# A change to a kernel

A Trainium2 kernel in Tile for eight cores. Each change is traced through the code before it is run; then its result is given, and at the end why.

## The inputs

From the reference program:

~~~python
kernel_name = 'mk_sandwich_d1_jaxref_r4_d6cbc8'
~~~

The reference program's inputs, by name, type and shape, before any split over the cores:

~~~text
L0_attn_x: bfloat16 [4, 1024, 256]
L0_attn_W_in: bfloat16 [512, 256]
L0_attn_conv_w: bfloat16 [256, 3]
L0_attn_W_x: bfloat16 [96, 256]
L0_attn_W_dt: bfloat16 [256, 64]
L0_attn_b_dt: bfloat16 [256]
L0_attn_A_log: bfloat16 [256, 16]
L0_attn_D_param: bfloat16 [256]
L0_attn_W_C: bfloat16 [256, 16]
L0_attn_W_out: bfloat16 [256, 256]
L0_ffn_gate_w: bfloat16 [8, 256]
L0_ffn_W1: bfloat16 [8, 256, 1024]
L0_ffn_b1: bfloat16 [8, 1024]
L0_ffn_W2: bfloat16 [8, 1024, 256]
L0_ffn_b2: bfloat16 [8, 256]
L0_ffn_sW1: bfloat16 [256, 1024]
L0_ffn_sb1: bfloat16 [1024]
L0_ffn_sW2: bfloat16 [1024, 256]
L0_ffn_sb2: bfloat16 [256]
~~~

## The kernel

This version passes the check below.

~~~python
from concourse import mybir
import concourse.bass as bass
from concourse.replica_groups import get_hbm_peer, logical_to_physical_core_id
from concourse.kernels.custom_comms.operand import get_peer_info
from concourse.libnrt import PhysicalAddress
F32 = mybir.dt.float32
BF = mybir.dt.bfloat16
ALU = mybir.AluOpType
AF = mybir.ActivationFunctionType
POOL = mybir.EngineType.Pool
T, D, N, R, H, F, E = 1024, 256, 16, 64, 256, 1024, 8
L = 512
NCH = T // L
HL = L // 2
TB = HL // 128
C = 96
EPS = 1e-5
DTEPS = 1e-5
def input_shard_spec():
    return {
        "L0_attn_x": (("core_a", "core_b"), None, None),
        "L0_attn_W_dt": ("hbm", None),
        "L0_attn_b_dt": ("hbm",),
        "L0_attn_A_log": ("hbm", None),
        "L0_attn_D_param": ("hbm",),
        "L0_attn_W_C": ("hbm", None),
    }
def rank_pa(arm, r):
    base = arm.logical - arm.logical % 8
    phys = logical_to_physical_core_id(base + r, arm.node_id_4)
    return PhysicalAddress.from_phys(phys % 128, node_id=arm.node_id_4)
def kernel(tc, ins, outs):
    nc = tc.nc
    from contextlib import ExitStack
    with ExitStack() as ctx:
        _body(ctx, tc, nc, ins, outs)
def _body(ctx, tc, nc, ins, outs):
    I = lambda n: ins["L0_attn_" + n]
    G = lambda n: ins["L0_ffn_" + n]
    V, S, P_, PE = nc.vector, nc.scalar, nc.gpsimd, nc.tensor
    cst = ctx.enter_context(tc.sbuf_pool(name="cst", bufs=1))
    drm = ctx.enter_context(tc.tile_pool(name="drm", bufs=1, space=bass.MemoryType.DRAM))
    wk = ctx.enter_context(tc.sbuf_pool(name="wk", bufs=2))
    ps = ctx.enter_context(tc.psum_pool(name="ps", bufs=1))
    def psum(tag, shape, dt=F32):
        return ps.tile(shape, dt, name=tag, tag=tag, bufs={"w": 4, "bx": 2, "ss": 1, "acc": 1}[tag])
    spid = nc.sync.partition_id()
    sh = spid % 2
    ah = nc.scalar.partition_id() % 2
    ph = nc.tensor.partition_id() % 2
    x = I("x")[0]
    xt = cst.tile([128, 8, D], BF, name="xt")
    xv = x.rearrange("(j p) d -> p j d", p=128)
    nc.sync.dma_start(out=xt[:, 0:5], in_=xv[:, 0:5])
    win = cst.tile([128, 4, D], BF, name="win")
    Win = I("W_in")
    cw = cst.tile([128, 2, 3], BF, name="cw")
    wxd = cst.tile([64, D], BF, name="wxd")
    wxb = cst.tile([16, D], BF, name="wxb")
    wxc = cst.tile([16, D], BF, name="wxc")
    wdt = cst.tile([128, R], BF, name="wdt")
    wc = cst.tile([128, N], BF, name="wc")
    vec = cst.tile([128, 2], BF, name="vec")
    alog = cst.tile([128, N], BF, name="alog")
    gw = cst.tile([8, H], BF, name="gw")
    nc.scalar.dma_start(out=wdt[:], in_=I("W_dt")[:, :])
    nc.scalar.dma_start(out=wc[:], in_=I("W_C")[:, :])
    nc.scalar.dma_start(out=gw[:], in_=G("gate_w")[:, :])
    nc.scalar.dma_start(out=alog[:], in_=I("A_log")[:, :])
    nc.sync.dma_start(out=cw[:, 0], in_=I("conv_w")[bass.ds(sh * 128, 128), :])
    nc.sync.dma_start(out=cw[:, 1], in_=I("conv_w")[bass.ds(128 - sh * 128, 128), :])
    nc.sync.dma_start(out=win[:, 0], in_=Win[bass.ds(sh * 128, 128), :])
    nc.sync.dma_start(out=win[:, 1], in_=Win[bass.ds(128 - sh * 128, 128), :])
    for t_, a, b in ((wxd, 0, 64), (wxc, 80, 96), (wxb, 64, 80)):
        nc.scalar.dma_start(out=t_[:, 0:128], in_=I("W_x")[a:b, bass.ds(ah * 128, 128)])
        nc.scalar.dma_start(out=t_[:, 128:256], in_=I("W_x")[a:b, bass.ds(128 - ah * 128, 128)])
    nc.sync.dma_start(out=xt[:, 5:8], in_=xv[:, 5:8])
    with nc.allow_non_contiguous_dma(reason="per-partition vectors"):
        nc.sync.dma_start(out=vec[:, 0:1], in_=I("b_dt")[:].rearrange("(p o) -> p o", o=1))
        nc.sync.dma_start(out=vec[:, 1:2], in_=I("D_param")[:].rearrange("(p o) -> p o", o=1))
    nc.sync.dma_start(out=win[:, 2:4], in_=Win[256:512, :].rearrange("(k p) d -> p k d", p=128))
    wout = cst.tile([128, 2, D], BF, name="wout")
    wo = I("W_out").rearrange("(k p) d -> p k d", p=128)
    nc.sync.dma_start(out=wout[:, :, 0:128], in_=wo[:, :, bass.ds(sh * 128, 128)])
    nc.sync.dma_start(out=wout[:, :, 128:256], in_=wo[:, :, bass.ds(128 - sh * 128, 128)])
    xres = cst.tile([128, NCH, TB, D], BF, name="xres")
    for c in range(NCH):
        nc.sync.dma_start(
            out=xres[:, c],
            in_=x[bass.ds(sh * HL + c * L, HL), :].rearrange("(j p) d -> p j d", p=128))
    yr = cst.tile([128, NCH, HL], BF, name="yr")
    big = drm.tile([8, NCH, 128, TB, D], BF, name="big")
    for q in range(8):
        nc.scalar.dma_start(out=big[q].rearrange("c p j d -> (c p j) d"), in_=x[0:512, :])
    b1 = cst.tile([8, E, 128], BF, name="b1")
    nc.sync.dma_start(out=b1[:], in_=G("b1").rearrange("e (k f) -> k e f", k=8))
    sb1 = cst.tile([8, 128], BF, name="sb1")
    nc.sync.dma_start(out=sb1[:], in_=G("sb1").rearrange("(k f) -> k f", k=8))
    b2 = cst.tile([8, H], BF, name="b2")
    nc.sync.dma_start(out=b2[0:8], in_=G("b2")[:, :])
    sb2 = cst.tile([1, H], BF, name="sb2")
    nc.sync.dma_start(out=sb2[:], in_=G("sb2").rearrange("(o f) -> o f", o=1))
    sw1 = cst.tile([128, 2, F], BF, name="sw1")
    nc.sync.dma_start(out=sw1[:], in_=G("sW1").rearrange("(k p) f -> p k f", p=128))
    sw2 = cst.tile([128, 8, H], BF, name="sw2")
    nc.sync.dma_start(out=sw2[:], in_=G("sW2").rearrange("(k p) f -> p k f", p=128))
    w1 = cst.tile([128, E, 2, F], BF, name="w1")
    w2 = cst.tile([128, E, 8, H], BF, name="w2")
    for e in range(E):
        nc.sync.dma_start(out=w1[:, e], in_=G("W1")[e].rearrange("(k p) f -> p k f", p=128))
        nc.sync.dma_start(out=w2[:, e], in_=G("W2")[e].rearrange("(k p) f -> p k f", p=128))
    warm = cst.tile([128, 512], BF, name="warm")
    V.memset(warm[:], 0.5)
    wps = psum("acc", [128, 512])
    for i in range(14):
        PE.matmul(wps[:], warm[:, 0:128], warm[:], start=True, stop=True)
    ident = cst.tile([128, 128], BF, name="ident")
    P_.memset(ident[:], 1.0)
    P_.affine_select(out=ident[:], in_=ident[:], compare_op=ALU.is_equal, fill=0.0, base=0,
                     pattern=[[-1, 128]], channel_multiplier=1)
    xnT = cst.tile([128, 2, T + 2], BF, name="xnT")
    P_.memset(xnT[:, :, 0:1], 0.0)
    P_.memset(xnT[:, :, T + 1:T + 2], 0.0)
    mhalf = cst.tile([128, 8], F32, name="mhalf")
    P_.memset(mhalf[:], -0.5)
    mv = cst.tile([128, 8, 2], F32, name="mv")
    rs = cst.tile([128, 8], F32, name="rs")
    def ln_stats(in_ap, mv_ap):
        st = wk.tile([128, 6], F32, name="st", tag="st", bufs=8)
        V.bn_stats(out=st[:], in_=in_ap)
        V.bn_aggr(out=mv_ap, in_=st[:])
    def rstd(out_ap, var_ap, eps=EPS):
        w = out_ap.shape[1]
        ve = wk.tile([128, 8], F32, name="ve", tag="ve", bufs=4)
        P_.tensor_scalar(out=ve[:, 0:w], in0=var_ap, scalar1=eps, scalar2=None, op0=ALU.add)
        P_.tensor_tensor(out=out_ap, in0=ve[:, 0:w], in1=mhalf[:, 0:w], op=ALU.pow)
    cwf = cst.tile([128, 2, 3], F32, name="cwf")
    dg = cst.tile([128, 2, 3, 128], BF, name="dg")
    wcv = cst.tile([128, 2, 2, 3, 128], BF, name="wcv")
    xn = cst.tile([128, 8, D], BF, name="xn")
    def attn_norm(lo_, hi_):
        for j in range(lo_, hi_):
            ln_stats(xt[:, j], mv[:, j])
        rstd(rs[:, lo_:hi_], mv[:, lo_:hi_, 1])
    def attn_xn(lo_, hi_):
        for j in range(lo_, hi_):
            V.tensor_scalar(out=xn[:, j], in0=xt[:, j], scalar1=mv[:, j, 0:1], scalar2=rs[:, j:j + 1],
                            op0=ALU.subtract, op1=ALU.mult)
        j = lo_
        while j < hi_:
            w = min(2, hi_ - j)
            pt = psum("w", [128, 2, 256])
            for hb in range(2):
                for i in range(w):
                    PE.matmul(pt[:, hb, i * 128:(i + 1) * 128], xn[:, j + i, hb * 128:(hb + 1) * 128], ident[:],
                              start=True, stop=True)
            S.copy(xnT[:, :, 1 + j * 128:1 + (j + w) * 128], pt[:, :, 0:w * 128])
            j += w
    attn_norm(0, 5)
    V.tensor_copy(cwf[:], cw[:])
    for k in range(2):
        for j in range(3):
            V.tensor_scalar(out=dg[:, k, j], in0=ident[:], scalar1=cwf[:, k, j:j + 1], scalar2=None, op0=ALU.mult)
    for k in range(2):
        for hb in range(2):
            pt = psum("w", [128, 512])
            PE.matmul(pt[:, 0:384], win[:, k, hb * 128:(hb + 1) * 128], dg[:, k], start=True, stop=True)
            S.copy(wcv[:, hb, k], pt[:, 0:384].rearrange("p (j e) -> p j e", j=3))
    attn_xn(0, 5)
    ptw = psum("w", [128, 512])
    PE.matmul(ptw[0:64, 0:128], wdt[:], ident[:], start=True, stop=True)
    PE.matmul(ptw[0:16, 128:256], wc[:], ident[:], start=True, stop=True)
    PE.matmul(ptw[:, 256:272], wxb[:, 0:128], ident[0:16, 0:16], start=True, stop=True)
    PE.matmul(ptw[:, 272:288], wxb[:, 128:256], ident[0:16, 0:16], start=True, stop=True)
    PE.matmul(ptw[:, 288:296], gw[:, 0:128], ident[0:8, 0:8], start=True, stop=True)
    PE.matmul(ptw[:, 296:304], gw[:, 128:256], ident[0:8, 0:8], start=True, stop=True)
    wdtT = cst.tile([64, 128], BF, name="wdtT")
    V.tensor_copy(wdtT[:], ptw[0:64, 0:128])
    wcT = cst.tile([16, 128], BF, name="wcT")
    V.tensor_copy(wcT[:], ptw[0:16, 128:256])
    wbg = cst.tile([128, 48], BF, name="wbg")
    V.tensor_copy(wbg[:], ptw[:, 256:304])
    wbT = wbg[:, 0:32].rearrange("p (k n) -> p k n", k=2)
    gT = wbg[:, 32:48].rearrange("p (k n) -> p k n", k=2)
    ptw = psum("w", [128, 512])
    for k in range(2):
        PE.matmul(ptw[:, k * 256:k * 256 + 128], wxd[:, k * 128:(k + 1) * 128], wdtT[:], start=True, stop=True)
        PE.matmul(ptw[:, k * 256 + 128:k * 256 + 256], wxc[:, k * 128:(k + 1) * 128], wcT[:], start=True, stop=True)
    wdc = cst.tile([128, 2, 2, 128], BF, name="wdc")
    V.tensor_copy(wdc[:], ptw[:].rearrange("p (k j d) -> p k j d", k=2, j=2))
    vecf = cst.tile([128, 2], F32, name="vecf")
    V.tensor_copy(vecf[:], vec[:])
    xs = cst.tile([128, 2, T], BF, name="xs")
    sp = cst.tile([128, T], F32, name="sp")
    sz = cst.tile([128, NCH, TB, D], BF, name="sz")
    wzT = cst.tile([128, 2, D], BF, name="wzT")
    woT = cst.tile([128, 2, D], BF, name="woT")
    def xs_chunk(c):
        for k in range(2):
            pt = psum("w", [128, 512])
            i = 0
            for hb in range(2):
                for j in range(3):
                    PE.matmul(pt[:], wcv[:, hb, k, j], xnT[:, hb, c * L + j:c * L + j + L],
                              start=i == 0, stop=i == 5)
                    i += 1
            S.activation(xs[:, k, c * L:(c + 1) * L], pt[:], AF.Silu)
    def dt_chunk(c):
        pt = psum("w", [128, 512])
        for k in range(2):
            PE.matmul(pt[:], wdc[:, k, 0], xs[:, k, c * L:(c + 1) * L], start=k == 0, stop=k == 1)
        S.activation(sp[:, c * L:(c + 1) * L], pt[:], AF.Softplus, bias=vecf[:, 0:1])
    def tr_weight(src, dst):
        pt = psum("w", [128, 512])
        for hb in range(2):
            for k in range(2):
                PE.matmul(pt[:, hb * 256 + k * 128:hb * 256 + (k + 1) * 128], src(k, hb), ident[:], start=True, stop=True)
        S.copy(dst[:], pt[:].rearrange("p (h e) -> p h e", h=2))
    def z_chunk(c):
        pt = psum("w", [128, 512])
        for tb in range(TB):
            for hb in range(2):
                PE.matmul(pt[:, tb * 256:(tb + 1) * 256],
                          xnT[:, hb, bass.ds(ph * HL + (1 + c * L + tb * 128), 128)],
                          wzT[:, hb], start=hb == 0, stop=hb == 1)
        S.activation(sz[:, c], pt[:].rearrange("p (j d) -> p j d", j=TB), AF.Silu)
    xs_chunk(0)
    dt_chunk(0)
    na = cst.tile([128, N], F32, name="na")
    S.activation(na[:], alog[:], AF.Exp)
    V.tensor_scalar(out=na[:], in0=na[:], scalar1=-1.0, scalar2=None, op0=ALU.mult)
    nab = cst.tile([128, N], F32, name="nab")
    V.tensor_scalar(out=nab[:], in0=na[:], scalar1=DTEPS, scalar2=None, op0=ALU.mult)
    def late_pre():
        attn_norm(5, 8)
        attn_xn(5, 8)
        xs_chunk(1)
        tr_weight(lambda k, hb: win[:, 2 + k, hb * 128:(hb + 1) * 128], wzT)
        tr_weight(lambda k, hb: wout[:, k, hb * 128:(hb + 1) * 128], woT)
        for c in range(NCH):
            z_chunk(c)
        dt_chunk(1)
    tri = cst.tile([128, 128], BF, name="tri")
    P_.memset(tri[:], 1.0)
    P_.affine_select(out=tri[:], in_=tri[:], compare_op=ALU.is_gt, fill=0.0, base=0,
                     pattern=[[1, 128]], channel_multiplier=-1)
    ones = cst.tile([128, 128], BF, name="ones")
    P_.memset(ones[:], 1.0)
    io = cst.tile([128, C], F32, name="io")
    P_.iota(io[:], [[1, C]], base=0, channel_multiplier=0, allow_small_or_imprecise_dtypes=True)
    iob = cst.tile([128, C], BF, name="iob")
    P_.tensor_copy(iob[:], io[:])
    sl = cst.tile([128, N], BF, name="sl")
    cc = ctx.enter_context(tc.collective(replica_groups=[list(range(8))], shared_outs=[yr[:], big[:]], sems=2 * NCH))
    out_v = outs[0].rearrange("b (c h j p) d -> p b h c j d", c=NCH, h=2, p=128)
    Ans = {}
    def exps(c):
        for n in range(N):
            An = Ans[c, n] = wk.tile([128, L], F32, name="An", tag="An", bufs=16)
            S.activation(An[:], sp[:, c * L:(c + 1) * L], AF.Exp, bias=nab[:, n:n + 1], scale=na[:, n:n + 1])
    def scan_chunk(c):
        cs = slice(c * L, (c + 1) * L)
        u = wk.tile([128, L], BF, name="u", tag="u", bufs=2)
        V.scalar_tensor_tensor(out=u[:], in0=sp[:, cs], scalar=DTEPS, in1=xs[:, 0, cs], op0=ALU.add, op1=ALU.mult)
        pt = psum("w", [128, 512])
        for q in range(L // 128):
            PE.matmul(pt[:, q * 128:(q + 1) * 128], u[:, q * 128:(q + 1) * 128], ident[:], start=True, stop=True)
        uT = wk.tile([128, L // 128, 128], BF, name="uT", tag="uT", bufs=2)
        V.tensor_copy(uT[:], pt[:].rearrange("p (q d) -> p q d", d=128))
        pt = psum("w", [128, 512])
        for q in range(L // 128):
            for k in range(2):
                PE.matmul(pt[:, q * 16:(q + 1) * 16], xs[:, k, c * L + q * 128:c * L + (q + 1) * 128], wbT[:, k],
                          start=k == 0, stop=k == 1)
        bt = wk.tile([128, L // 128, N], BF, name="bt", tag="bt", bufs=2)
        S.copy(bt[:], pt[:, 0:(L // 128) * 16].rearrange("p (q n) -> p q n", n=N))
        ss = psum("ss", [128, L])
        if c == 0:
            exps(0)
        for n in range(N):
            if c == 0 and n == 6:
                late_pre()
            An = Ans[c, n]
            dgb = wk.tile([128, L // 128, 128], BF, name="dgb", tag="dgb", bufs=4)
            P_.affine_select(out=dgb[:], in_=bt[:, :, n:n + 1].to_broadcast([128, L // 128, 128]),
                             compare_op=ALU.is_equal, fill=0.0, base=0,
                             pattern=[[0, L // 128], [-1, 128]], channel_multiplier=1)
            bx = psum("bx", [128, L])
            for q in range(L // 128):
                PE.matmul(bx[:, q * 128:(q + 1) * 128], uT[:, q], dgb[:, q], start=True, stop=True)
            sn = wk.tile([128, L], BF, name="sn", tag="sn", bufs=3)
            V.tensor_tensor_scan(out=sn[:], data0=An[:], data1=bx[:],
                                 initial=0.0 if c == 0 else sl[:, n:n + 1], op0=ALU.mult, op1=ALU.add)
            if c + 1 < NCH:
                P_.tensor_copy(sl[:, n:n + 1], sn[:, L - 1:L])
            PE.matmul(ss[:], ident[:], sn[:], start=n == 0, stop=n == N - 1)
        if c == 0:
            exps(1)
        pt = psum("w", [128, 512])
        for k in range(2):
            PE.matmul(pt[:], wdc[:, k, 1], xs[:, k, cs], start=k == 0, stop=k == 1)
        cb = wk.tile([128, L], BF, name="cb", tag="cb", bufs=2)
        S.copy(cb[:], pt[:])
        t1 = wk.tile([128, L], F32, name="t1", tag="t1", bufs=1)
        V.tensor_tensor(out=t1[:], in0=ss[:], in1=cb[:], op=ALU.mult)
        y = wk.tile([128, L], BF, name="y", tag="y", bufs=2)
        V.scalar_tensor_tensor(out=y[:], in0=xs[:, 0, cs], scalar=vecf[:, 1:2], in1=t1[:], op0=ALU.mult, op1=ALU.add)
        return y
    def route(c, y):
        x1 = wk.tile([128, TB, H], F32, name="x1", tag="x1", bufs=2)
        hi = wk.tile([128, TB, H], BF, name="hi", tag="hi", bufs=2)
        lo = wk.tile([128, TB, H], BF, name="lo", tag="lo", bufs=2)
        gt = wk.tile([128, TB, H], F32, name="gt", tag="ftmp", bufs=2)
        mv1 = wk.tile([128, 2, TB, 2], F32, name="mv1", tag="mv1", bufs=2)
        rs1 = wk.tile([128, 2, TB], F32, name="rs1", tag="rs1", bufs=2)
        pt = psum("w", [128, 512])
        for tb in range(TB):
            PE.matmul(pt[:, tb * 256:(tb + 1) * 256], y[:, bass.ds(ph * HL + tb * 128, 128)], woT[:, 0], start=True, stop=False)
            PE.matmul(pt[:, tb * 256:(tb + 1) * 256], yr[:, c, tb * 128:(tb + 1) * 128], woT[:, 1], start=False, stop=True)
        V.tensor_tensor(out=gt[:], in0=pt[:].rearrange("p (j d) -> p j d", j=TB), in1=sz[:, c], op=ALU.mult)
        for tb in range(TB):
            ln_stats(gt[:, tb], mv1[:, 0, tb])
        rstd(rs1[:, 0], mv1[:, 0, :, 1])
        for tb in range(TB):
            V.tensor_scalar(out=gt[:, tb], in0=gt[:, tb], scalar1=mv1[:, 0, tb, 0:1], scalar2=rs1[:, 0, tb:tb + 1],
                            op0=ALU.subtract, op1=ALU.mult)
        V.tensor_tensor(out=x1[:], in0=gt[:], in1=xres[:, c], op=ALU.add)
        for tb in range(TB):
            ln_stats(x1[:, tb], mv1[:, 1, tb])
        rstd(rs1[:, 1], mv1[:, 1, :, 1])
        xf = wk.tile([128, TB, H], F32, name="xf", tag="ftmp", bufs=2)
        for tb in range(TB):
            V.tensor_scalar(out=xf[:, tb], in0=x1[:, tb], scalar1=mv1[:, 1, tb, 0:1], scalar2=rs1[:, 1, tb:tb + 1],
                            op0=ALU.subtract, op1=ALU.mult)
        V.tensor_copy(hi[:], xf[:])
        V.tensor_tensor(out=lo[:], in0=xf[:], in1=hi[:], op=ALU.subtract)
        hT = wk.tile([128, 2, HL], BF, name="hT", tag="hT", bufs=2)
        lT = wk.tile([128, 2, HL], BF, name="lT", tag="lT", bufs=2)
        for src, dst in ((hi, hT), (lo, lT)):
            pt = psum("w", [128, 512])
            for hb in range(2):
                for tb in range(TB):
                    o = hb * HL + tb * 128
                    PE.matmul(pt[:, o:o + 128], src[:, tb, hb * 128:(hb + 1) * 128], ident[:], start=True, stop=True)
            S.copy(dst[:], pt[:].rearrange("p (k t) -> p k t", k=2))
        pl = psum("w", [128, 512])
        for tb in range(TB):
            i = 0
            for src in (hT, lT):
                for hb in range(2):
                    PE.matmul(pl[:, tb * 8:(tb + 1) * 8], src[:, hb, tb * 128:(tb + 1) * 128], gT[:, hb],
                              start=i == 0, stop=i == 3)
                    i += 1
        lg = wk.tile([128, TB, E], F32, name="lg", tag="lg", bufs=2)
        V.tensor_copy(lg[:], pl[:, 0:TB * 8].rearrange("p (j e) -> p j e", e=E))
        m8 = wk.tile([128, TB, 8], F32, name="m8", tag="m8", bufs=2)
        i8 = wk.tile([128, TB, 8], mybir.dt.uint16, name="i8", tag="i8", bufs=2)
        for tb in range(TB):
            V.max(out=m8[:, tb], in_=lg[:, tb])
            V.max_index(out=i8[:, tb], in_max=m8[:, tb], in_values=lg[:, tb])
        idf = wk.tile([128, TB, 2], F32, name="idf", tag="idf", bufs=2)
        V.tensor_copy(idf[:], i8[:, :, 0:2])
        df = wk.tile([128, TB], F32, name="df", tag="df", bufs=2)
        V.tensor_tensor(out=df[:], in0=m8[:, :, 0], in1=m8[:, :, 1], op=ALU.subtract)
        wa = wk.tile([128, TB, 2], F32, name="wa", tag="wa", bufs=2)
        th = wk.tile([128, TB], F32, name="th", tag="th", bufs=2)
        S.activation(th[:], df[:], AF.Tanh, scale=0.5)
        V.tensor_scalar(out=wa[:, :, 0], in0=th[:], scalar1=0.5, scalar2=0.5, op0=ALU.mult, op1=ALU.add)
        V.tensor_scalar(out=wa[:, :, 1], in0=th[:], scalar1=-0.5, scalar2=0.5, op0=ALU.mult, op1=ALU.add)
        mk = wk.tile([128, 2, TB, E], F32, name="mk", tag="mk", bufs=2)
        mb = wk.tile([128, TB, E], BF, name="mb", tag="mb", bufs=2)
        for k in range(2):
            for tb in range(TB):
                V.tensor_scalar(out=mk[:, k, tb], in0=io[:, 0:8], scalar1=idf[:, tb, k:k + 1], scalar2=None, op0=ALU.is_equal)
        V.tensor_tensor(out=mb[:], in0=mk[:, 0], in1=mk[:, 1], op=ALU.add)
        pp = psum("w", [128, 512])
        for tb in range(TB):
            PE.matmul(pp[:, tb * 8:(tb + 1) * 8], tri[:], mb[:, tb], start=True, stop=tb == 0)
            for q in range(tb):
                PE.matmul(pp[:, tb * 8:(tb + 1) * 8], ones[:], mb[:, q], start=False, stop=q == tb - 1)
        big_ = wk.tile([128, TB, E], F32, name="big_", tag="big_", bufs=2)
        V.tensor_scalar(out=big_[:], in0=mb[:], scalar1=-1024.0, scalar2=1024.0, op0=ALU.mult, op1=ALU.add)
        pos = wk.tile([128, TB, E], F32, name="pos", tag="pos", bufs=2)
        V.tensor_tensor(out=pos[:], in0=pp[:, 0:TB * 8].rearrange("p (j e) -> p j e", e=E), in1=big_[:], op=ALU.add)
        wt = wk.tile([128, TB, E], F32, name="wt", tag="wt", bufs=2)
        wtb = wk.tile([128, TB, E], BF, name="wtb", tag="wtb", bufs=2)
        for tb in range(TB):
            V.tensor_scalar(out=mk[:, 0, tb], in0=mk[:, 0, tb], scalar1=wa[:, tb, 0:1], scalar2=None, op0=ALU.mult)
            V.scalar_tensor_tensor(out=wt[:, tb, 0:8], in0=mk[:, 1, tb], scalar=wa[:, tb, 1:2], in1=mk[:, 0, tb],
                                   op0=ALU.mult, op1=ALU.add)
        V.tensor_copy(wtb[:], wt[:])
        Pm = wk.tile([128, TB, E, C], BF, name="Pm", tag="Pm", bufs=1)
        posb = wk.tile([128, TB, E], BF, name="posb", tag="posb", bufs=2)
        V.tensor_copy(posb[:], pos[:])
        for tb in range(TB):
            V.tensor_tensor(
                out=Pm[:, tb], in0=iob[:].unsqueeze(1).to_broadcast([128, E, C]),
                in1=posb[:, tb].unsqueeze(2).to_broadcast([128, E, C]), op=ALU.is_equal)
        xg = wk.tile([128, 2, E, C], BF, name="xg", tag="xg", bufs=1)
        for hf in range(2):
            for hb in range(2):
                pt = psum("w", [128, 512])
                for tb in range(TB):
                    PE.matmul(pt[:, 0:4 * C], hi[:, tb, hb * 128:(hb + 1) * 128], Pm[:, tb, 4 * hf:4 * hf + 4],
                              start=tb == 0, stop=tb == TB - 1)
                S.copy(xg[:, hb, 4 * hf:4 * hf + 4], pt[:, 0:4 * C].rearrange("p (e c) -> p e c", e=4))
        pw = psum("w", [128, 512])
        for e in range(E):
            for tb in range(TB):
                PE.matmul(pw[0:C, e * 8:e * 8 + 8], Pm[:, tb, e], wtb[:, tb, 0:8], start=tb == 0, stop=tb == TB - 1)
        ws = wk.tile([C, E * 8], F32, name="ws", tag="ws", bufs=2)
        V.tensor_copy(ws[:], pw[0:C, 0:E * 8])
        pw = psum("w", [128, 512])
        for tb in range(TB):
            PE.matmul(pw[0:8, tb * 128:(tb + 1) * 128], wtb[:, tb], ident[:], start=True, stop=True)
        wtT = wk.tile([8, HL], BF, name="wtT", tag="wtT", bufs=2)
        V.tensor_copy(wtT[:], pw[0:8, 0:HL])
        Sm = wk.tile([C, E, HL], BF, name="Sm", tag="Sm", bufs=1)
        for e2 in range(E // 2):
            pt = psum("w", [128, 512])
            for e in range(2):
                for tb in range(TB):
                    o = e * HL + tb * 128
                    PE.matmul(pt[0:C, o:o + 128], Pm[:, tb, 2 * e2 + e], ident[:], start=True, stop=True)
            S.copy(Sm[:, 2 * e2:2 * e2 + 2], pt[0:C, :].rearrange("p (e t) -> p e t", e=2))
        return dict(x1=x1, hT=hT, wtT=wtT, xg=xg, ws=ws, Sm=Sm)
    def shared(c, st):
        hT, wtT = st["hT"], st["wtT"]
        accp = psum("acc", [128, TB, H])
        acc = [accp[:, tb] for tb in range(TB)]
        PE.matmul(accp[:], ones[0:1, :], sb2[:].unsqueeze(1).to_broadcast([1, TB, H]), start=True, stop=False)
        sg = wk.tile([128, 8, HL], BF, name="sg", tag="sg", bufs=1)
        for f2 in range(4):
            pt = psum("w", [128, 512])
            PE.matmul(pt[:], sb1[:], ident[0:8, 2 * f2:2 * f2 + 2].unsqueeze(2).to_broadcast([8, 2, HL]), start=True, stop=False)
            for f in range(2):
                fb = 2 * f2 + f
                for hb in range(2):
                    PE.matmul(pt[:, f * HL:(f + 1) * HL], sw1[:, hb, fb * 128:(fb + 1) * 128], hT[:, hb],
                              start=False, stop=f == 1 and hb == 1)
            S.activation(sg[:, 2 * f2:2 * f2 + 2], pt[:].rearrange("p (f t) -> p f t", f=2), AF.Gelu)
        for tb in range(TB):
            PE.matmul(acc[tb], wtT[:, tb * 128:(tb + 1) * 128], b2[:], start=False, stop=False)
            for fb in range(8):
                PE.matmul(acc[tb], sg[:, fb, tb * 128:(tb + 1) * 128], sw2[:, fb], start=False, stop=False)
        st["acc"] = acc
    def experts(c, st, e_lo, e_hi):
        xg, ws, Sm, acc = st["xg"], st["ws"], st["Sm"], st["acc"]
        for e in range(e_lo, e_hi):
            hg = wk.tile([128, 8, C], BF, name="hg", tag="hg", bufs=2)
            for f4 in range(2):
                pt = psum("w", [128, 512])
                PE.matmul(pt[:, 0:4 * C], b1[:, e], ident[0:8, 4 * f4:4 * f4 + 4].unsqueeze(2).to_broadcast([8, 4, C]), start=True, stop=False)
                for f in range(4):
                    fb = 4 * f4 + f
                    for hb in range(2):
                        PE.matmul(pt[:, f * C:(f + 1) * C], w1[:, e, hb, fb * 128:(fb + 1) * 128], xg[:, hb, e],
                                  start=False, stop=f == 3 and hb == 1)
                S.activation(hg[:, 4 * f4:4 * f4 + 4], pt[:, 0:4 * C].rearrange("p (f c) -> p f c", f=4), AF.Gelu)
            py = psum("w", [128, 512])
            for fb in range(8):
                PE.matmul(py[0:C, 0:H], hg[:, fb], w2[:, e, fb], start=fb == 0, stop=fb == 7)
            ys = wk.tile([C, H], BF, name="ys", tag="ys", bufs=2)
            V.tensor_scalar(out=ys[:], in0=py[0:C, 0:H], scalar1=ws[:, e * 9:e * 9 + 1], scalar2=None, op0=ALU.mult)
            for tb in range(TB):
                PE.matmul(acc[tb], Sm[:, e, tb * 128:(tb + 1) * 128], ys[:], start=False, stop=e == E - 1 and tb == TB - 1)
    def final(c, st):
        x1, acc = st["x1"], st["acc"]
        mv2 = wk.tile([128, TB, 2], F32, name="mv2", tag="mv2", bufs=2)
        rs2 = wk.tile([128, TB], F32, name="rs2", tag="rs2", bufs=2)
        ob = wk.tile([128, TB, H], BF, name="ob", tag="ob", bufs=2)
        of = wk.tile([128, TB, H], F32, name="of", tag="ftmp", bufs=2)
        for tb in range(TB):
            ln_stats(acc[tb], mv2[:, tb])
            rstd(rs2[:, tb:tb + 1], mv2[:, tb, 1:2])
            V.tensor_scalar(out=of[:, tb], in0=acc[tb], scalar1=mv2[:, tb, 0:1], scalar2=rs2[:, tb:tb + 1],
                            op0=ALU.subtract, op1=ALU.mult)
            V.tensor_tensor(out=ob[:, tb], in0=of[:, tb], in1=x1[:, tb], op=ALU.add)
        return ob
    def exchange(send_y, send_o):
        for arm in tc.SwitchCoreId([POOL], n=128):
            r = arm.logical % 8
            h = r & 1
            if send_y is not None:
                c, y = send_y
                p = get_hbm_peer(arm.pa)
                cc.remote_dma(yr[:, c], y[:, (1 - h) * HL:(2 - h) * HL], remote_sem=cc.sems[c], pid=p.peer_pid,
                              routing_id=p.peer_routing_id, dma_engine_mask=p.peer_dma_mask)
            if send_o is not None:
                c, ob = send_o
                sem = cc.sems[NCH + c]
                if r != 0:
                    p = get_peer_info(arm.pa, rank_pa(arm, 0))
                    cc.remote_dma(big[r, c], ob[:], remote_sem=sem, pid=p.peer_pid,
                                  routing_id=p.peer_routing_id, dma_engine_mask=p.peer_dma_mask)
                else:
                    tot = sum(bin(get_peer_info(rank_pa(arm, q), arm.pa).peer_dma_mask).count("1") for q in range(1, 8))
                    cc.wait_inc(sem, tot, acquire=[big[1:, c]])
        if send_y is not None:
            cc.wait_inc(cc.sems[send_y[0]], 16, acquire=[yr[:, send_y[0]]])
    def store(c, ob):
        for r in range(8):
            src = ob[:] if r == 0 else big[r, c]
            (nc.sync, nc.scalar)[r % 2 if c == NCH - 1 else 0].dma_start(out=out_v[:, r // 2, r % 2, c], in_=src)
    y0 = scan_chunk(0)
    exchange((0, y0), None)
    f0 = route(0, y0)
    y1 = scan_chunk(1)
    shared(0, f0)
    experts(0, f0, 0, 4)
    exchange((1, y1), None)
    experts(0, f0, 4, 8)
    o0 = final(0, f0)
    f1 = route(1, y1)
    shared(1, f1)
    exchange(None, (0, o0))
    experts(1, f1, 0, 8)
    o1 = final(1, f1)
    store(0, o0)
    exchange(None, (1, o1))
    store(1, o1)
~~~

## The check

Each version is built for the chip and then run in the instruction-level simulator with its race detector on. The run must end, and the outputs must be finite and agree with the reference within bounds. A version can fail by a data race, a semaphore race, a deadlock, NaN or inf, wrong values, a read of memory that it has not written, or a refusal by the build. The simulator fills memory that was never written with NaN and refuses most reads of bytes that still belong to an earlier tile. Tile gives a tile its slot at its first write; tiles of one tag take their slots in the order in which the code first writes them, while other ready work may be reordered; a deadlock over slots is found when the kernel is built.

## Change 1, to the kernel above

~~~diff
--- before.py
+++ after.py
@@ -89,9 +89,6 @@
             out=xres[:, c],
             in_=x[bass.ds(sh * HL + c * L, HL), :].rearrange("(j p) d -> p j d", p=128))
     yr = cst.tile([128, NCH, HL], BF, name="yr")
-    big = drm.tile([8, NCH, 128, TB, D], BF, name="big")
-    for q in range(8):
-        nc.scalar.dma_start(out=big[q].rearrange("c p j d -> (c p j) d"), in_=x[0:512, :])
     b1 = cst.tile([8, E, 128], BF, name="b1")
     nc.sync.dma_start(out=b1[:], in_=G("b1").rearrange("e (k f) -> k e f", k=8))
     sb1 = cst.tile([8, 128], BF, name="sb1")
@@ -109,6 +106,9 @@
     for e in range(E):
         nc.sync.dma_start(out=w1[:, e], in_=G("W1")[e].rearrange("(k p) f -> p k f", p=128))
         nc.sync.dma_start(out=w2[:, e], in_=G("W2")[e].rearrange("(k p) f -> p k f", p=128))
+    big = drm.tile([8, NCH, 128, TB, D], BF, name="big")
+    for q in range(8):
+        nc.sync.dma_start(out=big[q].rearrange("c p j d -> (c p j) d"), in_=x[0:512, :])
     warm = cst.tile([128, 512], BF, name="warm")
     V.memset(warm[:], 0.5)
     wps = psum("acc", [128, 512])
@@ -137,7 +137,7 @@
     cwf = cst.tile([128, 2, 3], F32, name="cwf")
     dg = cst.tile([128, 2, 3, 128], BF, name="dg")
     wcv = cst.tile([128, 2, 2, 3, 128], BF, name="wcv")
-    xn = cst.tile([128, 8, D], BF, name="xn")
+    xn = xt
     def attn_norm(lo_, hi_):
         for j in range(lo_, hi_):
             ln_stats(xt[:, j], mv[:, j])
@@ -195,27 +195,42 @@
     sz = cst.tile([128, NCH, TB, D], BF, name="sz")
     wzT = cst.tile([128, 2, D], BF, name="wzT")
     woT = cst.tile([128, 2, D], BF, name="woT")
-    def xs_chunk(c):
-        for k in range(2):
-            pt = psum("w", [128, 512])
-            i = 0
-            for hb in range(2):
-                for j in range(3):
-                    PE.matmul(pt[:], wcv[:, hb, k, j], xnT[:, hb, c * L + j:c * L + j + L],
-                              start=i == 0, stop=i == 5)
-                    i += 1
-            S.activation(xs[:, k, c * L:(c + 1) * L], pt[:], AF.Silu)
+    na = cst.tile([128, N], F32, name="na")
+    nab = cst.tile([128, N], F32, name="nab")
+    onec = cst.tile([128, 1], F32, name="onec")
+    P_.memset(onec[:], 1.0)
+    def xs_mm(c, k):
+        pt = psum("w", [128, 512])
+        i = 0
+        for hb in range(2):
+            for j in range(3):
+                PE.matmul(pt[:], wcv[:, hb, k, j], xnT[:, hb, c * L + j:c * L + j + L],
+                          start=i == 0, stop=i == 5)
+                i += 1
+        return pt
+    def silu3(out, pt, tag):
+        e_ = wk.tile([128, 512], F32, name="sil", tag="sil", bufs=1)
+        S.activation(e_[:], pt, AF.Exp, scale=-1.0)
+        S.activation(e_[:], e_[:], AF.Ln, bias=onec[:])
+        S.activation(e_[:], e_[:], AF.Exp, scale=-1.0)
+        V.tensor_tensor(out=out, in0=pt, in1=e_[:], op=ALU.mult)
     def dt_chunk(c):
         pt = psum("w", [128, 512])
         for k in range(2):
             PE.matmul(pt[:], wdc[:, k, 0], xs[:, k, c * L:(c + 1) * L], start=k == 0, stop=k == 1)
-        S.activation(sp[:, c * L:(c + 1) * L], pt[:], AF.Softplus, bias=vecf[:, 0:1])
-    def tr_weight(src, dst):
+        a_ = wk.tile([128, 512], F32, name="sil", tag="sil", bufs=1)
+        S.activation(a_[:], pt[:], AF.Abs, bias=vecf[:, 0:1])
+        r_ = wk.tile([128, 512], F32, name="spr", tag="spr", bufs=1)
+        V.tensor_scalar(out=r_[:], in0=pt[:], scalar1=vecf[:, 0:1], scalar2=0.0, op0=ALU.add, op1=ALU.max)
+        S.activation(a_[:], a_[:], AF.Exp, scale=-1.0)
+        S.activation(a_[:], a_[:], AF.Ln, bias=onec[:])
+        V.tensor_tensor(out=sp[:, c * L:(c + 1) * L], in0=a_[:], in1=r_[:], op=ALU.add)
+    def tr_weight(src, dst, sc):
         pt = psum("w", [128, 512])
         for hb in range(2):
             for k in range(2):
                 PE.matmul(pt[:, hb * 256 + k * 128:hb * 256 + (k + 1) * 128], src(k, hb), ident[:], start=True, stop=True)
-        S.copy(dst[:], pt[:].rearrange("p (h e) -> p h e", h=2))
+        S.activation(dst[:], pt[:].rearrange("p (h e) -> p h e", h=2), AF.Copy, scale=sc)
     def z_chunk(c):
         pt = psum("w", [128, 512])
         for tb in range(TB):
@@ -223,23 +238,17 @@
                 PE.matmul(pt[:, tb * 256:(tb + 1) * 256],
                           xnT[:, hb, bass.ds(ph * HL + (1 + c * L + tb * 128), 128)],
                           wzT[:, hb], start=hb == 0, stop=hb == 1)
-        S.activation(sz[:, c], pt[:].rearrange("p (j d) -> p j d", j=TB), AF.Silu)
-    xs_chunk(0)
+        tz = wk.tile([128, 512], F32, name="spr", tag="spr", bufs=1)
+        S.activation(tz[:], pt[:], AF.Tanh, scale=0.5)
+        V.scalar_tensor_tensor(out=sz[:, c], in0=tz[:].rearrange("p (j d) -> p j d", j=TB), scalar=1.0,
+                               in1=pt[:].rearrange("p (j d) -> p j d", j=TB), op0=ALU.add, op1=ALU.mult)
+    for k in range(2):
+        pt = xs_mm(0, k)
+        S.activation(xs[:, k, 0:L], pt[:], AF.Silu)
     dt_chunk(0)
-    na = cst.tile([128, N], F32, name="na")
     S.activation(na[:], alog[:], AF.Exp)
     V.tensor_scalar(out=na[:], in0=na[:], scalar1=-1.0, scalar2=None, op0=ALU.mult)
-    nab = cst.tile([128, N], F32, name="nab")
     V.tensor_scalar(out=nab[:], in0=na[:], scalar1=DTEPS, scalar2=None, op0=ALU.mult)
-    def late_pre():
-        attn_norm(5, 8)
-        attn_xn(5, 8)
-        xs_chunk(1)
-        tr_weight(lambda k, hb: win[:, 2 + k, hb * 128:(hb + 1) * 128], wzT)
-        tr_weight(lambda k, hb: wout[:, k, hb * 128:(hb + 1) * 128], woT)
-        for c in range(NCH):
-            z_chunk(c)
-        dt_chunk(1)
     tri = cst.tile([128, 128], BF, name="tri")
     P_.memset(tri[:], 1.0)
     P_.affine_select(out=tri[:], in_=tri[:], compare_op=ALU.is_gt, fill=0.0, base=0,
@@ -254,53 +263,53 @@
     cc = ctx.enter_context(tc.collective(replica_groups=[list(range(8))], shared_outs=[yr[:], big[:]], sems=2 * NCH))
     out_v = outs[0].rearrange("b (c h j p) d -> p b h c j d", c=NCH, h=2, p=128)
     Ans = {}
-    def exps(c):
-        for n in range(N):
-            An = Ans[c, n] = wk.tile([128, L], F32, name="An", tag="An", bufs=16)
+    Us = {}
+    def exps(c, lo_=0, hi_=N):
+        for n in range(lo_, hi_):
+            An = Ans[c, n] = wk.tile([128, L], F32, name="An", tag="An", bufs=12)
             S.activation(An[:], sp[:, c * L:(c + 1) * L], AF.Exp, bias=nab[:, n:n + 1], scale=na[:, n:n + 1])
-    def scan_chunk(c):
+    def prep(c):
         cs = slice(c * L, (c + 1) * L)
-        u = wk.tile([128, L], BF, name="u", tag="u", bufs=2)
-        V.scalar_tensor_tensor(out=u[:], in0=sp[:, cs], scalar=DTEPS, in1=xs[:, 0, cs], op0=ALU.add, op1=ALU.mult)
-        pt = psum("w", [128, 512])
-        for q in range(L // 128):
-            PE.matmul(pt[:, q * 128:(q + 1) * 128], u[:, q * 128:(q + 1) * 128], ident[:], start=True, stop=True)
-        uT = wk.tile([128, L // 128, 128], BF, name="uT", tag="uT", bufs=2)
-        V.tensor_copy(uT[:], pt[:].rearrange("p (q d) -> p q d", d=128))
         pt = psum("w", [128, 512])
         for q in range(L // 128):
             for k in range(2):
                 PE.matmul(pt[:, q * 16:(q + 1) * 16], xs[:, k, c * L + q * 128:c * L + (q + 1) * 128], wbT[:, k],
                           start=k == 0, stop=k == 1)
         bt = wk.tile([128, L // 128, N], BF, name="bt", tag="bt", bufs=2)
-        S.copy(bt[:], pt[:, 0:(L // 128) * 16].rearrange("p (q n) -> p q n", n=N))
-        ss = psum("ss", [128, L])
-        if c == 0:
-            exps(0)
-        for n in range(N):
-            if c == 0 and n == 6:
-                late_pre()
-            An = Ans[c, n]
-            dgb = wk.tile([128, L // 128, 128], BF, name="dgb", tag="dgb", bufs=4)
-            P_.affine_select(out=dgb[:], in_=bt[:, :, n:n + 1].to_broadcast([128, L // 128, 128]),
-                             compare_op=ALU.is_equal, fill=0.0, base=0,
-                             pattern=[[0, L // 128], [-1, 128]], channel_multiplier=1)
-            bx = psum("bx", [128, L])
-            for q in range(L // 128):
-                PE.matmul(bx[:, q * 128:(q + 1) * 128], uT[:, q], dgb[:, q], start=True, stop=True)
-            sn = wk.tile([128, L], BF, name="sn", tag="sn", bufs=3)
-            V.tensor_tensor_scan(out=sn[:], data0=An[:], data1=bx[:],
-                                 initial=0.0 if c == 0 else sl[:, n:n + 1], op0=ALU.mult, op1=ALU.add)
-            if c + 1 < NCH:
-                P_.tensor_copy(sl[:, n:n + 1], sn[:, L - 1:L])
-            PE.matmul(ss[:], ident[:], sn[:], start=n == 0, stop=n == N - 1)
-        if c == 0:
-            exps(1)
+        V.tensor_copy(bt[:], pt[:, 0:(L // 128) * 16].rearrange("p (q n) -> p q n", n=N))
+        u = wk.tile([128, L], BF, name="u", tag="u", bufs=2)
+        V.scalar_tensor_tensor(out=u[:], in0=sp[:, cs], scalar=DTEPS, in1=xs[:, 0, cs], op0=ALU.add, op1=ALU.mult)
+        pt = psum("w", [128, 512])
+        for q in range(L // 128):
+            PE.matmul(pt[:, q * 128:(q + 1) * 128], u[:, q * 128:(q + 1) * 128], ident[:], start=True, stop=True)
+        uT = wk.tile([128, L // 128, 128], BF, name="uT", tag="uT", bufs=2)
+        V.tensor_copy(uT[:], pt[:].rearrange("p (q d) -> p q d", d=128))
+        Us[c] = (u, uT, bt)
+    def prep_c(c):
         pt = psum("w", [128, 512])
         for k in range(2):
-            PE.matmul(pt[:], wdc[:, k, 1], xs[:, k, cs], start=k == 0, stop=k == 1)
+            PE.matmul(pt[:], wdc[:, k, 1], xs[:, k, c * L:(c + 1) * L], start=k == 0, stop=k == 1)
         cb = wk.tile([128, L], BF, name="cb", tag="cb", bufs=2)
         S.copy(cb[:], pt[:])
+        Us[c] += (cb,)
+    def scan_n(c, n, ss):
+        u, uT, bt = Us[c][0:3]
+        dgb = wk.tile([128, L // 128, 128], BF, name="dgb", tag="dgb", bufs=4)
+        P_.affine_select(out=dgb[:], in_=bt[:, :, n:n + 1].to_broadcast([128, L // 128, 128]),
+                         compare_op=ALU.is_equal, fill=0.0, base=0,
+                         pattern=[[0, L // 128], [-1, 128]], channel_multiplier=1)
+        bx = psum("bx", [128, L])
+        for q in range(L // 128):
+            PE.matmul(bx[:, q * 128:(q + 1) * 128], uT[:, q], dgb[:, q], start=True, stop=True)
+        sn = wk.tile([128, L], BF, name="sn", tag="sn", bufs=3)
+        V.tensor_tensor_scan(out=sn[:], data0=Ans[c, n][:], data1=bx[:],
+                             initial=0.0 if c == 0 else sl[:, n:n + 1], op0=ALU.mult, op1=ALU.add)
+        if c + 1 < NCH:
+            P_.tensor_copy(sl[:, n:n + 1], sn[:, L - 1:L])
+        PE.matmul(ss[:], ident[:], sn[:], start=n == 0, stop=n == N - 1)
+    def scan_y(c, ss):
+        cs = slice(c * L, (c + 1) * L)
+        cb = Us[c][3]
         t1 = wk.tile([128, L], F32, name="t1", tag="t1", bufs=1)
         V.tensor_tensor(out=t1[:], in0=ss[:], in1=cb[:], op=ALU.mult)
         y = wk.tile([128, L], BF, name="y", tag="y", bufs=2)
@@ -396,7 +405,7 @@
             V.tensor_tensor(
                 out=Pm[:, tb], in0=iob[:].unsqueeze(1).to_broadcast([128, E, C]),
                 in1=posb[:, tb].unsqueeze(2).to_broadcast([128, E, C]), op=ALU.is_equal)
-        xg = wk.tile([128, 2, E, C], BF, name="xg", tag="xg", bufs=1)
+        xg = wk.tile([128, 2, E, C], BF, name="xg", tag="xg", bufs=2)
         for hf in range(2):
             for hb in range(2):
                 pt = psum("w", [128, 512])
@@ -415,7 +424,7 @@
             PE.matmul(pw[0:8, tb * 128:(tb + 1) * 128], wtb[:, tb], ident[:], start=True, stop=True)
         wtT = wk.tile([8, HL], BF, name="wtT", tag="wtT", bufs=2)
         V.tensor_copy(wtT[:], pw[0:8, 0:HL])
-        Sm = wk.tile([C, E, HL], BF, name="Sm", tag="Sm", bufs=1)
+        Sm = wk.tile([C, E, HL], BF, name="Sm", tag="Sm", bufs=2)
         for e2 in range(E // 2):
             pt = psum("w", [128, 512])
             for e in range(2):
@@ -424,6 +433,13 @@
                     PE.matmul(pt[0:C, o:o + 128], Pm[:, tb, 2 * e2 + e], ident[:], start=True, stop=True)
             S.copy(Sm[:, 2 * e2:2 * e2 + 2], pt[0:C, :].rearrange("p (e t) -> p e t", e=2))
         return dict(x1=x1, hT=hT, wtT=wtT, xg=xg, ws=ws, Sm=Sm)
+    pt = psum("w", [128, 512])
+    PE.matmul(pt[:, 64:72], sb1[:], ident[0:8, 0:8], start=True, stop=True)
+    for e in range(E):
+        PE.matmul(pt[:, e * 8:(e + 1) * 8], b1[:, e], ident[0:8, 0:8], start=True, stop=True)
+    bT = cst.tile([128, 72], F32, name="bT")
+    V.tensor_copy(bT[:], pt[:, 0:72])
+    sb1T = bT[:, 64:72]
     def shared(c, st):
         hT, wtT = st["hT"], st["wtT"]
         accp = psum("acc", [128, TB, H])
@@ -432,13 +448,12 @@
         sg = wk.tile([128, 8, HL], BF, name="sg", tag="sg", bufs=1)
         for f2 in range(4):
             pt = psum("w", [128, 512])
-            PE.matmul(pt[:], sb1[:], ident[0:8, 2 * f2:2 * f2 + 2].unsqueeze(2).to_broadcast([8, 2, HL]), start=True, stop=False)
             for f in range(2):
                 fb = 2 * f2 + f
                 for hb in range(2):
                     PE.matmul(pt[:, f * HL:(f + 1) * HL], sw1[:, hb, fb * 128:(fb + 1) * 128], hT[:, hb],
-                              start=False, stop=f == 1 and hb == 1)
-            S.activation(sg[:, 2 * f2:2 * f2 + 2], pt[:].rearrange("p (f t) -> p f t", f=2), AF.Gelu)
+                              start=hb == 0, stop=hb == 1)
+                S.activation(sg[:, fb], pt[:, f * HL:(f + 1) * HL], AF.Gelu, bias=sb1T[:, fb:fb + 1])
         for tb in range(TB):
             PE.matmul(acc[tb], wtT[:, tb * 128:(tb + 1) * 128], b2[:], start=False, stop=False)
             for fb in range(8):
@@ -450,18 +465,26 @@
             hg = wk.tile([128, 8, C], BF, name="hg", tag="hg", bufs=2)
             for f4 in range(2):
                 pt = psum("w", [128, 512])
-                PE.matmul(pt[:, 0:4 * C], b1[:, e], ident[0:8, 4 * f4:4 * f4 + 4].unsqueeze(2).to_broadcast([8, 4, C]), start=True, stop=False)
+                byd = c == 1
+                if not byd:
+                    PE.matmul(pt[:, 0:4 * C], b1[:, e], ident[0:8, 4 * f4:4 * f4 + 4].unsqueeze(2).to_broadcast([8, 4, C]), start=True, stop=False)
                 for f in range(4):
                     fb = 4 * f4 + f
                     for hb in range(2):
                         PE.matmul(pt[:, f * C:(f + 1) * C], w1[:, e, hb, fb * 128:(fb + 1) * 128], xg[:, hb, e],
-                                  start=False, stop=f == 3 and hb == 1)
-                S.activation(hg[:, 4 * f4:4 * f4 + 4], pt[:, 0:4 * C].rearrange("p (f c) -> p f c", f=4), AF.Gelu)
+                                  start=byd and hb == 0, stop=hb == 1 if byd else f == 3 and hb == 1)
+                pv = pt[:, 0:4 * C].rearrange("p (f c) -> p f c", f=4)
+                if byd:
+                    hp = wk.tile([128, 4, C], F32, name="hp", tag="hp", bufs=2)
+                    V.tensor_tensor(out=hp[:], in0=pv, op=ALU.add,
+                                    in1=bT[:, e * 8 + 4 * f4:e * 8 + 4 * f4 + 4].unsqueeze(2).to_broadcast([128, 4, C]))
+                    pv = hp[:]
+                S.activation(hg[:, 4 * f4:4 * f4 + 4], pv, AF.Gelu)
             py = psum("w", [128, 512])
             for fb in range(8):
                 PE.matmul(py[0:C, 0:H], hg[:, fb], w2[:, e, fb], start=fb == 0, stop=fb == 7)
             ys = wk.tile([C, H], BF, name="ys", tag="ys", bufs=2)
-            V.tensor_scalar(out=ys[:], in0=py[0:C, 0:H], scalar1=ws[:, e * 9:e * 9 + 1], scalar2=None, op0=ALU.mult)
+            S.activation(ys[:], py[0:C, 0:H], AF.Copy, scale=ws[:, e * 9:e * 9 + 1])
             for tb in range(TB):
                 PE.matmul(acc[tb], Sm[:, e, tb * 128:(tb + 1) * 128], ys[:], start=False, stop=e == E - 1 and tb == TB - 1)
     def final(c, st):
@@ -502,16 +525,45 @@
         for r in range(8):
             src = ob[:] if r == 0 else big[r, c]
             (nc.sync, nc.scalar)[r % 2 if c == NCH - 1 else 0].dma_start(out=out_v[:, r // 2, r % 2, c], in_=src)
-    y0 = scan_chunk(0)
+    prep(0)
+    exps(0, 0, 12)
+    ss = psum("ss", [128, L])
+    for n in range(N):
+        scan_n(0, n, ss)
+        if n == 0:
+            attn_norm(5, 8)
+        if n == 2:
+            attn_xn(5, 8)
+            exps(0, 12, 16)
+        if n == 4:
+            silu3(xs[:, 0, L:2 * L], xs_mm(1, 0)[:], "a")
+        if n == 5:
+            silu3(xs[:, 1, L:2 * L], xs_mm(1, 1)[:], "b")
+        if n == 7:
+            prep_c(0)
+            dt_chunk(1)
+        if n == 9:
+            prep(1)
+            prep_c(1)
+        if n == 11:
+            tr_weight(lambda k, hb: win[:, 2 + k, hb * 128:(hb + 1) * 128], wzT, 1.0)
+            tr_weight(lambda k, hb: wout[:, k, hb * 128:(hb + 1) * 128], woT, 0.5)
+    exps(1)
+    y0 = scan_y(0, ss)
+    for c in range(NCH):
+        z_chunk(c)
     exchange((0, y0), None)
     f0 = route(0, y0)
-    y1 = scan_chunk(1)
+    ss = psum("ss", [128, L])
+    for n in range(N):
+        scan_n(1, n, ss)
+    y1 = scan_y(1, ss)
     shared(0, f0)
     experts(0, f0, 0, 4)
     exchange((1, y1), None)
+    f1 = route(1, y1)
     experts(0, f0, 4, 8)
     o0 = final(0, f0)
-    f1 = route(1, y1)
     shared(1, f1)
     exchange(None, (0, o0))
     experts(1, f1, 0, 8)
~~~

### Trace

1. Hunks in order.
 - `big` and its eight fills move behind the weight loads, from `nc.scalar` to `nc.sync`.
 - `xn = xt` replaces a 4096 B tile.
 - `xs_chunk` splits into `xs_mm`, with `silu3` for chunk 1. `dt_chunk` builds softplus from Abs/Exp/Ln. `tr_weight` gets a scale and `z_chunk` uses Tanh. New items are `onec` and the tags `sil` and `spr` (bufs 1).
 - `late_pre` is removed and its work spread over the scan loop. `scan_chunk` splits into `prep`, `prep_c`, `scan_n`, `scan_y`. `An` falls from 16 to 12 bufs.
 - `xg` and `Sm` go to 2 bufs.
 - `bT` is new; `shared` takes its bias from it; `experts` uses `hp` for `c == 1`; the `ys` scaling moves to ScalarE.
 - The driver is reordered: `route(1)` precedes `experts(0, f0, 4, 8)`.

2. `big`. Could a peer's `cc.remote_dma(big[r, c], ...)` land before the local fill? The fills still precede `tc.collective(... shared_outs=[yr[:], big[:]] ...)`, with `big` named there. The change of queue gives no ordering by itself, since the Trainium skill's DMA page says that only a completion semaphore orders DMAs; Tile tracks the writes of `big` as before. The body of the collective's ready signal is not printed, but its inputs are unchanged.

3. `xn = xt`. Is raw x needed after normalisation? Readers of `xt` are `ln_stats(xt[:, j], ...)` and the subtract itself. `attn_norm(0, 5)` runs before `attn_xn(0, 5)`, and rows 5..7 get `attn_norm(5, 8)` at n=0 and `attn_xn(5, 8)` at n=2. Input and output are the identical pattern, so no shifted overlap arises. The residual uses `xres`. It closes.

4. SBUF growth: sil +2048, spr +2048, hp 2×1536 = +3072, xg +3072, Sm +4096, bT +288, onec +32; minus xn 4096 and An 4×2048 = 8192. Net is +2368. The total is near the limit, so it is added with 32 B rounding.
 - `cst`: early tiles from xt through sb2 make 15872; sw1+sw2 8192 → 24064; w1+w2 65536 → 89600; warm, ident, xnT (4128) → 95008; mhalf, mv, rs, cwf → 95168; dg, wcv → 99776; wdtT, wcT, wbg, wdc, vecf → 101440; xs, sp, sz, wzT, woT → 113728; na, nab, onec, tri, ones, io, iob, sl, bT → 115296.
 - `wk`: st, ve 384; An 24576 → 24960; sil, spr → 29056; u, uT, bt → 33408; dgb, sn → 40576; cb, t1, y → 46720; x1, hi, lo, ftmp → 59008; mv1, rs1, hT, lT → 63232; small routing tiles through wtb → 64576; Pm, posb → 67712; xg → 73856; ws, wtT, Sm → 83584; sg, hg, ys, hp → 94848; mv2, rs2, ob → 97024.
 - Sum 212320. The skill's SBUF page gives 224 − 16 = about 208 KiB, leaving about 500 B. It fits, narrowly.

5. `An` slots, first chunk. `exps(0, 0, 12)` fills all 12. At n=2 `exps(0, 12, 16)` asks for four: An 12, 13, 14 follow scans 0, 1, 2, but An 15 needs scan 3, later in the code. Does scan 3 need ScalarE work queued behind An 15? It needs `dgb` (GpSimd from `bt`), `bx` (PE from `uT`) and An 3. `bt` is now `V.tensor_copy`, `uT` also VectorE, both finished in `prep(0)`. No cycle: scan 3 is ready work that may go ahead.

6. `An` slots, second chunk. `exps(1)` asks for 16. Slots free through scan (0,15) give An(1,0)..An(1,11); An(1,12) waits for scan (1,0), whose code stands after `z_chunk`, `exchange` and `route(0)`. Does scan (1,0) depend on An(1,12)? It needs An(1,0), `bt`/`uT` of `prep(1)` (n=9), `sl`, and `ss`, freed by `scan_y(0)`, which needs `cb` from `prep_c(0)` (n=7). None of that is later ScalarE work. `route(0)` does need Tanh and copies from ScalarE; those use other tags and are ready, so they can overtake the waiting Exp. `exchange` is a GpSimd switch needing y0; its peers likewise send y0 without An(1,12). Whether the switch fences other engines' scheduling is not in the printed lines; it names `[POOL]` only. No cycle is shown.

7. Other tags. `w` tiles, four slots, are each written and drained before `silu3` or `dt_chunk` holds more than one. `sil` goes dt0, silu a, silu b, dt1; `spr` goes dt0, dt1, z0, z1; each earlier use ends before its successor is required. `ftmp` runs gt0, xf0, gt1, xf1, of0, of1: gt0 and xf0 end inside `route(0)`. x1, hT, wtT, ws, xg, Sm have two slots for two live chunks; `Pm` with one is drained by the end of `route(0)`. `acc`: shared(1) still follows `final(0, f0)`.

8. Arithmetic. `silu3`: exp(−ln(1+exp(−x)))·x = x·sigmoid(x). Softplus: ln(1+exp(−|v|)) + max(v,0), with bias in both branches. `z_chunk`: (tanh(x/2)+1)·x = 2·silu(x); the missing half is `tr_weight(..., woT, 0.5)`, exact in bf16, applied to both woT halves. All consistent.

9. Data order. `xs_mm(1, k)` at n=4,5 reads xnT columns 512..1025; those come from `attn_xn(0,5)`, `attn_xn(5,8)` and the zeroed last column. `dt_chunk(1)` at n=7 follows both xs halves; `prep(1)` at n=9 follows sp. `z_chunk` follows wzT at n=11. `Us[c] += (cb,)` happens after `prep(c)` in both cases, so `Us[c][3]` exists. `onec` is memset before use.

10. Bias hunk. `PE.matmul(pt[:, e * 8:(e + 1) * 8], b1[:, e], ident[0:8, 0:8])` gives column k = b1[e, k·128+p], matching `bT[:, e * 8 + 4 * f4 ...]`; sb1 sits at 64..71. Every group there is one matmul, so a later `first_mm` clearing the bank's bits hurts nothing. In `shared`, start is `hb == 0`: f=0 completes before f=1 starts, so the PSUM page's warning on two open groups does not bite. With `byd`, f groups run likewise in sequence, and `c == 0` keeps the bias matmul as opener. The half-bank Gelu read against the next PE write is one tensor, one bank; Tile serialises it.

11. Operands. Each new VectorE instruction has one PSUM tensor input: pt with `e_`, pt with `tz`, pv with bT. GpSimd gains no PSUM operand. ScalarE `AF.Copy` takes `scale=ws[:, e * 9:e * 9 + 1]`, fp32 on 96 partitions from 0, matching `py[0:C]`; the ScalarE page allows per-partition scale pointers. e=7 gives column 63 of 64.

12. No fault has been found. The riskiest point is An(1,12) waiting on scan (1,0) past the exchange; it closes because scan (1,0) needs no later ScalarE work. Second is the space left, about 500 B. The forecast is a pass, with residual doubt on those two.

Verdict before the run: it passes the check (chance of passing: 72 in 100).

### Result

The version passed the check.

## Why change 1 passed

A near version deadlocked:

~~~text
concourse.bass_interp.DeadlockException: Deadlock detected!
Tile acc_1866 (needed by I-1867, InstMatmult from kernel.py::447) is waiting for a slot of tag 'acc' (without tag= or offset=, a tile's tag is its name) of pool 'ps' (bufs=1); all of that tag's slots are held by acc_1208.
Tile w_1653 (needed by I-1654, InstMatmult from kernel.py::419) is waiting for a slot of tag 'w' (without tag= or offset=, a tile's tag is its name) of pool 'ps' (bufs=4); all of that tag's slots are held by w_1637, w_1641, w_1645, w_1649.
[cut]
~~~

From that version to this one:

~~~diff
--- before.py
+++ after.py
@@ -210,5 +210,5 @@
         return pt
     def silu3(out, pt, tag):
-        e_ = wk.tile([128, 512], F32, name="sil", tag="sil", bufs=2)
+        e_ = wk.tile([128, 512], F32, name="sil", tag="sil", bufs=1)
         S.activation(e_[:], pt, AF.Exp, scale=-1.0)
         S.activation(e_[:], e_[:], AF.Ln, bias=onec[:])
@@ -219,5 +219,5 @@
         for k in range(2):
             PE.matmul(pt[:], wdc[:, k, 0], xs[:, k, c * L:(c + 1) * L], start=k == 0, stop=k == 1)
-        a_ = wk.tile([128, 512], F32, name="sil", tag="sil", bufs=2)
+        a_ = wk.tile([128, 512], F32, name="sil", tag="sil", bufs=1)
         S.activation(a_[:], pt[:], AF.Abs, bias=vecf[:, 0:1])
         r_ = wk.tile([128, 512], F32, name="spr", tag="spr", bufs=1)
@@ -267,5 +267,5 @@
     def exps(c, lo_=0, hi_=N):
         for n in range(lo_, hi_):
-            An = Ans[c, n] = wk.tile([128, L], F32, name="An", tag="An", bufs=14)
+            An = Ans[c, n] = wk.tile([128, L], F32, name="An", tag="An", bufs=12)
             S.activation(An[:], sp[:, c * L:(c + 1) * L], AF.Exp, bias=nab[:, n:n + 1], scale=na[:, n:n + 1])
     def prep(c):
@@ -406,5 +406,5 @@
                 out=Pm[:, tb], in0=iob[:].unsqueeze(1).to_broadcast([128, E, C]),
                 in1=posb[:, tb].unsqueeze(2).to_broadcast([128, E, C]), op=ALU.is_equal)
-        xg = wk.tile([128, 2, E, C], BF, name="xg", tag="xg", bufs=1)
+        xg = wk.tile([128, 2, E, C], BF, name="xg", tag="xg", bufs=2)
         for hf in range(2):
             for hb in range(2):
@@ -425,5 +425,5 @@
         wtT = wk.tile([8, HL], BF, name="wtT", tag="wtT", bufs=2)
         V.tensor_copy(wtT[:], pw[0:8, 0:HL])
-        Sm = wk.tile([C, E, HL], BF, name="Sm", tag="Sm", bufs=1)
+        Sm = wk.tile([C, E, HL], BF, name="Sm", tag="Sm", bufs=2)
         for e2 in range(E // 2):
             pt = psum("w", [128, 512])
@@ -527,5 +527,5 @@
             (nc.sync, nc.scalar)[r % 2 if c == NCH - 1 else 0].dma_start(out=out_v[:, r // 2, r % 2, c], in_=src)
     prep(0)
-    exps(0, 0, 14)
+    exps(0, 0, 12)
     ss = psum("ss", [128, L])
     for n in range(N):
@@ -535,5 +535,5 @@
         if n == 2:
             attn_xn(5, 8)
-            exps(0, 14, 16)
+            exps(0, 12, 16)
         if n == 4:
             silu3(xs[:, 0, L:2 * L], xs_mm(1, 0)[:], "a")
~~~

The riskiest edit moves `f1 = route(1, y1)` ahead of `experts(0, f0, 4, 8)`. Chunk 0's `xg` and `Sm` are still read by experts 4 to 7 while `route(1)` writes chunk 1's. With `bufs=2` on both tags, chunk 1 gets its own slots, its copies drain the `w` tiles, and the experts proceed. In the kernel before the change `bufs=1` was enough, because `route(1)` stood after `final(0, f0)`.

The near version kept `bufs=1`. The second `xg` needs the slot that experts 4 to 7 free, and their `w` tiles are first written after `route(1)`'s. The four holders, `w_1637` to `w_1649`, are likely the four `xg` gather tiles (the shown message does not name `xg`): their ids step by 4, which fits a tile, two matmuls and a copy. `w_1653`, at line 419, is then the `pw` matmul that comes next. `acc_1866` is `shared(1)`, waiting for `final(0)` to free `acc_1208`, which waits for those experts.

`Sm` with one slot would stop the same way: its loop also has four `w` tiles (not run alone). The deciding rule, first writes of one tag in code order, is the check's; the message confirms the full slots. The smaller `An` and `sil` give back 6144 of the 7168 bytes that the second slots of `xg` and `Sm` take.

On a chip. No chip run of this version is shown, and a pass in the simulator leaves that open.

The trace in hindsight. The forecast was right. Step 7 decided it: "xg, Sm have two slots for two live chunks". It gives no walk through the moved `route(1)`, and step 12 names An(1,12) as the riskiest point instead; the near version's message points to the slots of step 7.

Step 1 is false in "its work spread over the scan loop": both `z_chunk` calls stand after the loop, behind `scan_y(0, ss)`. Step 11 overstates in "Each new VectorE instruction has one PSUM tensor input": the add into `sp` reads `a_` and `r_`, both in SBUF, so the count is at most one, which is still within the rule.

The sums of step 4 recount to 212320 of about 212,800 bytes, about 500 left. The pass settles that the build fits and that the An(1,12) wait of step 6 closes. Step 2 leaned on the unprinted ready signal and step 6 on the unprinted fencing of the switch; the pass settles both for the simulator only.

To carry over. When a producer of the next chunk is moved ahead of the last readers of the current one, count the slots of every tag those readers hold, and check whether the producer's blocked copies can fill a shared PSUM tag that the readers also need.
